# A change to a kernel

A Trainium2 kernel in Tile for eight cores. Each change is traced through the code before it is run; then its result is given, and at the end why.

## The inputs

From the reference program:

~~~python
kernel_name = 'mk_decoder_postln_d1_seqx_r8_86984d'
~~~

The reference program's inputs, by name, type and shape, before any split over the cores:

~~~text
x: bfloat16 [32, 56, 128]
ctx_768: bfloat16 [32, 1500, 96]
L0_attn_Wq: bfloat16 [16, 8, 128]
L0_attn_Wk: bfloat16 [4, 8, 128]
L0_attn_Wv: bfloat16 [4, 8, 128]
L0_attn_Wp: bfloat16 [128, 128]
L0_attn_bp: bfloat16 [128]
L0_xattn_Wq: bfloat16 [128, 512]
L0_xattn_Wk: bfloat16 [96, 512]
L0_xattn_Wv: bfloat16 [96, 512]
L0_xattn_Wo: bfloat16 [512, 128]
L0_xattn_bo: bfloat16 [128]
L0_ffn_gate_w: bfloat16 [128, 8]
L0_ffn_w_gate: bfloat16 [8, 128, 256]
L0_ffn_w_up: bfloat16 [8, 128, 256]
L0_ffn_w_down: bfloat16 [8, 256, 128]
L0_ffn_ws_gate: bfloat16 [128, 256]
L0_ffn_ws_up: bfloat16 [128, 256]
L0_ffn_ws_down: bfloat16 [256, 128]
~~~

## The kernel

This version passes the check below. Lines that stand in the diff are not repeated here, as marked.

~~~python
from concourse import mybir
from concourse.masks import make_identity
# ... lines 3 to 8 stand in the diff
NB, T, C = 4, 56, 128
NK, KP, KT, D = 1500, 125, 12, 96
HX = 8
QW = HX * T
EPS = 1e-5
def input_shard_spec():
    m = ("core_a", "core_b", "hbm")
    return {"x": (m, None, None), "ctx_768": (m, None, None)}
def kernel(tc, ins, outs):
# ... lines 18 to 24 stand in the diff
        pU = es.enter_context(tc.psum_pool(name="pU", bufs=2))
        pM = es.enter_context(tc.psum_pool(name="pM", bufs=2))
        def misc(dt=F32):
            return pM.tile([128, 512 if dt == F32 else 1024], dt, name="misc", tag="misc")
        def ubank(dt=F32):
# ... lines 30 to 35 stand in the diff
        wp_n = cst.tile([128, C], BF, name="wp_n")
        xwq = cst.tile([128, 512], BF, name="xwq")
        xwk = cst.tile([D, 512], BF, name="xwk")
        xwv = cst.tile([D, 512], BF, name="xwv")
        xwo = cst.tile([128, 4, C], BF, name="xwo")
        bcol = cst.tile([128, 2], BF, name="bcol")
        ctxn = cst.tile([KP, NB, KT, D + 1], BF, name="ctxn")
        wg = cst.tile([128, 9, 256], BF, name="wg")
# ... lines 44 to 81 stand in the diff
        nc.sync.dma_start(out=wg[:, 0:8, :], in_=ins["L0_ffn_w_gate"][:, :, :].rearrange("e h d -> h e d"))
        nc.sync.dma_start(out=wg[:, 8, :], in_=ins["L0_ffn_ws_gate"][:, :])
        nc.sync.dma_start(out=wu[:, 0:8, :], in_=ins["L0_ffn_w_up"][:, :, :].rearrange("e h d -> h e d"))
# ... lines 85 to 375 stand in the diff
            cc.remote_dma_broadcast_einops(evB[:], resB[:].rearrange("p i c -> p (i c)"), remote_sem=sb, repeat="R p f -> S p R f")
            cc.wait_inc(sa, 16, acquire=[evA[:]])
            cc.wait_inc(sb, 16, acquire=[evB[:]])
        nc.sync.dma_start(out=of[0:112], in_=evA[:, :, 0:C])
        nc.scalar.dma_start(out=of[112:168], in_=evA[0:T, :, C : 2 * C])
        nc.sync.dma_start(out=of[168:224], in_=evB[:])
~~~

## The check

Each version is built for the chip and then run in the instruction-level simulator with its race detector on. The run must end, and the outputs must be finite and agree with the reference within bounds. A version can fail by a data race, a semaphore race, a deadlock, NaN or inf, wrong values, a read of memory that it has not written, or a refusal by the build. The simulator fills memory that was never written with NaN and refuses most reads of bytes that still belong to an earlier tile. Tile gives a tile its slot at its first write; tiles of one tag take their slots in the order in which the code first writes them, while other ready work may be reordered; a deadlock over slots is found when the kernel is built. The race detector takes semaphore waits and drains, with what follows from them, as order. Queue order serves between TensorE's matmuls and transposes, except in the row-tile case below; on another engine it does not order a compute instruction's write after an earlier compute instruction's read, whatever the distance. It also counts as data races, when nothing orders them, two engines on one PSUM bank and 32-partition quadrant, reads included; two matmuls from different row tiles of one tiling mode into one bank and quadrant; and two Pool instructions in which different Q7 cores both read or both write the same 16 partitions, the cores being counted from each operand's start partition. A wait on an engine's compute instruction covers its earlier compute instructions. Most reads of SBUF or PSUM bytes last written under another tensor's name are refused, padding included.

## Change 1, to the kernel above

~~~diff
--- before.py
+++ after.py
@@ -3,6 +3,7 @@
 BF = mybir.dt.bfloat16
 HF = mybir.dt.float16
 F32 = mybir.dt.float32
+PF = mybir.dt.float32
 ACT = mybir.ActivationFunctionType
 ALU = mybir.AluOpType
 AX = mybir.AxisListType
@@ -18,7 +19,9 @@
     nc = tc.nc
     x_in, ctx_in, out = ins["x"], ins["ctx_768"], outs[0]
     from contextlib import ExitStack
-    with ExitStack() as es:
+    ET = mybir.EngineType
+    ENGS = {ET.PE, ET.Activation, ET.DVE, ET.Pool, ET.SP}
+    with ExitStack() as es, ExitStack() as es2:
         cst = es.enter_context(tc.sbuf_pool(name="cst", bufs=1))
         wk = es.enter_context(tc.sbuf_pool(name="wk", bufs=2))
         pS = es.enter_context(tc.psum_pool(name="pS", bufs=2))
@@ -30,6 +33,7 @@
             return pU.tile([128, 512 if dt == F32 else 1024], dt, name="U", tag="U")
         def big():
             return pS.tile([128, 2, 512], F32, name="big", tag="big")
+        es2.enter_context(tc.manual_schedule(engines=ENGS))
         xT = cst.tile([128, NB * T], BF, name="xT")
         wq_n = cst.tile([128, C], BF, name="wq_n")
         wkv_n = cst.tile([64, C], BF, name="wkv_n")
@@ -44,38 +48,55 @@
         wu = cst.tile([128, 9, 256], BF, name="wu")
         wd = cst.tile([128, 9, 2, C], BF, name="wd")
         gw = cst.tile([128, 8], BF, name="gw")
-        def load_ctx(b, eng):
-            eng.dma_start(out=ctxn[:, b, :, 0:D], in_=ctx_in[b].rearrange("(p t) d -> p t d", t=KT))
+        evA = cst.tile([112, 8, 2 * C], BF, name="evA")
+        evB = cst.tile([T, 8, C], BF, name="evB")
+        resA = cst.tile([112, 2, C], BF, name="resA")
+        resB = cst.tile([T, 1, C], BF, name="resB")
+        ones = cst.tile([128, 256], BF, name="ones")
+        warm = cst.tile([128, 8], F32, name="warm")
+        ident = cst.tile([128, 128], BF, name="ident")
+        caus = cst.tile([128, T], BF, name="caus")
+        id16 = cst.tile([128, 128], HF, name="id16")
+        Cm = cst.tile([128, 128], BF, name="Cm")
+        avg = cst.tile([128, 1], BF, name="avg")
+        wqT = cst.tile([128, 4, 4, 32], BF, name="wqT")
+        wkT = cst.tile([128, 4, 32], BF, name="wkT")
+        wvT = cst.tile([128, 32], BF, name="wvT")
+        kT = cst.tile([128, 2, 2, 64], HF, name="kT")
+        vr = cst.tile([128, 2, 4, 9], PF, name="vr")
+        mhalf = cst.tile([128, 1], F32, name="mhalf")
+        econ = cst.tile([128, 8], F32, name="econ")
         nc.scalar.dma_start(out=wq_n[:], in_=ins["L0_attn_Wq"][:, :, :].rearrange("h d c -> (h d) c"))
         nc.scalar.dma_start(out=wkv_n[0:32, :], in_=ins["L0_attn_Wk"][:, :, :].rearrange("h d c -> (h d) c"))
         nc.scalar.dma_start(out=wkv_n[32:64, :], in_=ins["L0_attn_Wv"][:, :, :].rearrange("h d c -> (h d) c"))
         nc.sync.dma_start_transpose(xT[:], x_in[:, :, :].rearrange("b q c -> (b q) c"))
-        warm = cst.tile([128, 8], F32, name="warm")
         nc.vector.memset(warm[:], 0.0)
-        nc.scalar.activation(warm[:, 0:4], warm[:, 4:8], ACT.Exp)
-        ident = cst.tile([128, 128], BF, name="ident")
-        make_identity(nc, ident[:])
-        ones = cst.tile([128, 512], BF, name="ones")
+        nc.vector.memset(ident[:], 0.0)
+        nc.vector.memset(caus[:], 0.0)
         nc.vector.memset(ones[:], 1.0)
         nc.vector.memset(ctxn[:, :, :, D : D + 1], 1.0)
-        load_ctx(0, nc.sync)
-        nc.sync.dma_start(out=xwq[:], in_=ins["L0_xattn_Wq"][:, :])
-        nc.sync.dma_start(out=xwk[:], in_=ins["L0_xattn_Wk"][:, :])
-        nc.sync.dma_start(out=wp_n[:], in_=ins["L0_attn_Wp"][:, :])
-        caus = cst.tile([128, T], BF, name="caus")
-        nc.vector.memset(caus[:], 0.0)
+        nc.scalar.activation(warm[:, 0:4], warm[:, 4:8], ACT.Exp)
+        nc.gpsimd.affine_select(out=ident[:], in_=ident[:], pattern=[[-1, 128]], compare_op=ALU.not_equal,
+                                fill=1.0, base=0, channel_multiplier=1)
         for b in range(2):
             nc.gpsimd.affine_select(
                 out=caus[64 * b : 64 * b + 64, :], in_=caus[64 * b : 64 * b + 64, :], pattern=[[1, T]],
                 compare_op=ALU.is_ge, fill=-1e30, base=0, channel_multiplier=-1)
-        nc.gpsimd.dma_start(out=bcol[:, 0:1], in_=ins["L0_attn_bp"][:].unsqueeze(1))
-        nc.gpsimd.dma_start(out=bcol[:, 1:2], in_=ins["L0_xattn_bo"][:].unsqueeze(1))
-        nc.gpsimd.dma_start(out=xwv[:], in_=ins["L0_xattn_Wv"][:, :])
-        nc.gpsimd.dma_start(out=xwo[:], in_=ins["L0_xattn_Wo"][:, :].rearrange("(j p) c -> p j c", p=128))
-        mhalf = cst.tile([128, 1], F32, name="mhalf")
         nc.gpsimd.memset(mhalf[:], -0.5)
-        econ = cst.tile([128, 8], F32, name="econ")
         nc.gpsimd.memset(econ[:], 2.718281828459045)
+        nc.gpsimd.memset(resA[:, 1, :], 0.0)
+        nc.gpsimd.memset(evA[0:1, 0, 0:2], 0.0)
+        nc.gpsimd.memset(evB[0:1, 0, 0:2], 0.0)
+        def load_ctx(b, eng):
+            eng.dma_start(out=ctxn[:, b, :, 0:D], in_=ctx_in[b].rearrange("(p t) d -> p t d", t=KT))
+        nc.sync.dma_start(out=wp_n[:], in_=ins["L0_attn_Wp"][:, :])
+        load_ctx(0, nc.sync)
+        nc.sync.dma_start(out=xwq[:], in_=ins["L0_xattn_Wq"][:, :])
+        nc.sync.dma_start(out=xwk[:], in_=ins["L0_xattn_Wk"][:, :])
+        nc.sync.dma_start(out=bcol[:, 0:1], in_=ins["L0_attn_bp"][:].unsqueeze(1))
+        nc.sync.dma_start(out=bcol[:, 1:2], in_=ins["L0_xattn_bo"][:].unsqueeze(1))
+        nc.sync.dma_start(out=xwo[:], in_=ins["L0_xattn_Wo"][:, :].rearrange("(j p) c -> p j c", p=128))
+        nc.sync.dma_start(out=xwv[:], in_=ins["L0_xattn_Wv"][:, :])
         for b in range(1, NB):
             load_ctx(b, nc.sync)
         nc.sync.dma_start(out=gw[:], in_=ins["L0_ffn_gate_w"][:, :])
@@ -85,291 +106,451 @@
         nc.sync.dma_start(out=wu[:, 8, :], in_=ins["L0_ffn_ws_up"][:, :])
         nc.sync.dma_start(out=wd[:, 0:8, :, :], in_=ins["L0_ffn_w_down"][:, :, :].rearrange("e (k p) h -> p e k h", p=128))
         nc.sync.dma_start(out=wd[:, 8, :, :], in_=ins["L0_ffn_ws_down"][:, :].rearrange("(k p) h -> p k h", p=128))
-        id16 = cst.tile([128, 128], HF, name="id16")
-        nc.vector.tensor_copy(id16[:], ident[:])
-        Cm = cst.tile([128, 128], BF, name="Cm")
-        nc.vector.tensor_scalar_add(Cm[:], ident[:], -1.0 / 128)
-        avg = cst.tile([128, 1], BF, name="avg")
+        nc.vector.memset(wqT[:], 0.0)
+        nc.vector.memset(wkT[:], 0.0)
+        nc.vector.memset(kT[:], 0.0)
+        nc.vector.memset(vr[:, :, :, 8:9], 1.0)
         nc.vector.memset(avg[:], 1.0 / 128)
-        wqT = cst.tile([128, 4, 4, 32], BF, name="wqT")
-        nc.vector.memset(wqT[:], 0.0)
-        wkT = cst.tile([128, 4, 32], BF, name="wkT")
-        nc.vector.memset(wkT[:], 0.0)
-        wvT = cst.tile([128, 32], BF, name="wvT")
-        kT = cst.tile([128, 2, 2, 64], HF, name="kT")
-        nc.vector.memset(kT[:], 0.0)
-        vr = cst.tile([128, 2, 4, 9], HF, name="vr")
-        nc.vector.memset(vr[:, :, :, 8:9], 1.0)
-        sel8 = cst.tile([8, 8, 128], BF, name="sel8")
-        pt = misc(BF)
-        nc.tensor.transpose(pt[:, 0:128], wq_n[:], ident[:])
-        nc.tensor.transpose(pt[:, 128:192], wkv_n[:], ident[0:64, 0:64])
-        nc.vector.tensor_copy(wqT[:, :, :, 0:8], pt[:, 0:128].rearrange("p (g h d) -> p h g d", g=4, h=4))
-        nc.scalar.copy(wkT[:, :, 0:8], pt[:, 128:160].rearrange("p (g d) -> p g d", g=4))
-        nc.scalar.copy(wvT[:], pt[:, 160:192])
-        def rstd(var, n):
-            ve = wk.tile([128, 1], F32, name="ve")
-            rs = wk.tile([128, 1], F32, name="rs")
-            nc.vector.tensor_scalar_add(ve[:n, :], var, EPS)
-            nc.gpsimd.tensor_tensor(rs[:n, :], ve[:n, :], mhalf[:n, :], op=ALU.pow)
-            return rs[:n, :]
-        def ln_t(po, n, bias, dst):
+        x1T = cst.tile([128, NB * T], HF, name="x1T")
+        qpT = cst.tile([D, NB, QW], HF, name="qpT")
+        M = cst.tile([128, HX, D], HF, name="M")
+        VO = cst.tile([D, HX, C], HF, name="VO")
+        WpC = cst.tile([64, 2, C], HF, name="WpC")
+        bias = cst.tile([128, 2], F32, name="bias")
+        ctxT = cst.tile([D, NB, KT, KP], BF, name="ctxT")
+        wt = cst.tile([128, 4, 3, 128], BF, name="wt")
+        x2T = cst.tile([128, NB, T], HF, name="x2T")
+        xw = cst.tile([128, 8, NB, T], HF, name="xw")
+        vcopy, acopy = nc.vector.tensor_copy, nc.scalar.copy
+        def dummies(n, w=256):
+            d = ubank()
+            for _ in range(n):
+                nc.tensor.matmul(d[:, 0:w], lhsT=ones[:, 0:128], rhs=ones[:, 0:w], start=True, stop=True)
+        def ln_t(po, n, bias, dst, fast):
             sq = wk.tile([128, 112], BF, name="sq")
-            nc.scalar.activation(sq[:, :n], po, ACT.Square, bias=bias)
             zb = wk.tile([128, 112], F32, name="zb")
-            nc.vector.tensor_scalar(zb[:, :n], po, bias, None, op0=ALU.add)
+            if fast:
+                nc.scalar.activation(sq[:, :n], po, ACT.Square, bias=bias)
+                nc.vector.tensor_scalar(zb[:, :n], po, bias, None, op0=ALU.add)
+            else:
+                nc.vector.tensor_scalar(zb[:, :n], po, bias, None, op0=ALU.add)
+                nc.vector.tensor_tensor(sq[:, :n], zb[:, :n], zb[:, :n], op=ALU.mult)
+            yield
             pv = misc()
             nc.tensor.matmul(pv[0:n, 0:1], lhsT=sq[:, :n], rhs=avg[:], start=True, stop=True)
             ve = wk.tile([128, 1], F32, name="ve")
             rs = wk.tile([128, 1], HF, name="rs16")
             nc.vector.tensor_scalar_add(ve[:n, :], pv[0:n, 0:1], EPS)
             nc.gpsimd.tensor_tensor(rs[:n, :], ve[:n, :], mhalf[:n, :], op=ALU.pow)
+            yield
+            yield
             pb = misc()
             nc.tensor.matmul(pb[:, 0:n], lhsT=rs[:n, :].to_broadcast([n, 128]), rhs=id16[0:n, 0:n], start=True, stop=True)
             nc.vector.tensor_tensor(dst, zb[:, :n], pb[:, 0:n], op=ALU.mult)
+            yield
         def layernorm(ps, dst, n):
             st = wk.tile([128, 6], F32, name="st")
             ag = wk.tile([128, 2], F32, name="ag")
+            ve = wk.tile([128, 1], F32, name="ve")
+            rs = wk.tile([128, 1], F32, name="rs")
             nc.vector.bn_stats(st[:n, :], ps)
             nc.vector.bn_aggr(ag[:n, :], st[:n, :])
-            rs = rstd(ag[:n, 1:2], n)
-            nc.vector.tensor_scalar(dst, ps, ag[:n, 0:1], rs, op0=ALU.subtract, op1=ALU.mult)
-        x1T = cst.tile([128, NB * T], HF, name="x1T")
-        qpT = cst.tile([D, NB, QW], HF, name="qpT")
-        M = cst.tile([128, HX, D], HF, name="M")
-        VO = cst.tile([D, HX, C], HF, name="VO")
-        WpC = cst.tile([64, 2, C], HF, name="WpC")
-        bias = cst.tile([128, 2], F32, name="bias")
-        def selfattn_scores(i):
+            nc.vector.tensor_scalar_add(ve[:n, :], ag[:n, 1:2], EPS)
+            nc.gpsimd.tensor_tensor(rs[:n, :], ve[:n, :], mhalf[:n, :], op=ALU.pow)
+            nc.vector.tensor_scalar(dst, ps, ag[:n, 0:1], rs[:n, :], op0=ALU.subtract, op1=ALU.mult)
+        def masks(S):
+            for g2 in range(2):
+                for b in range(2):
+                    nc.tensor.matmul(S[64 * b : 64 * b + 64, g2, 0:224], lhsT=ident[:, 64 * b : 64 * b + 64], rhs=caus[:].unsqueeze(1).to_broadcast([128, 4, T]), start=True, stop=False)
+        def qkv(i, alloc):
             xTi = xT[:, 112 * i : 112 * i + 112]
-            pq = misc()
+            pq = alloc()
             for h in range(4):
                 nc.tensor.matmul(pq[:, 112 * h : 112 * h + 112], lhsT=wqT[:, h, :, :].rearrange("p g d -> p (g d)"), rhs=xTi, start=True, stop=True)
-            pk = misc()
+            pk = alloc()
             nc.tensor.matmul(pk[:, 0:112], lhsT=wkT[:].rearrange("p g d -> p (g d)"), rhs=xTi, start=True, stop=True)
             for b in range(2):
                 nc.tensor.matmul(pk[64 * b : 64 * b + T, 128:160], lhsT=xT[:, 112 * i + T * b : 112 * i + T * b + T], rhs=wvT[:], start=True, stop=True)
+            return pq, pk
+        def qkv_copy(i, pq, pk, second):
             qT = wk.tile([128, 4, 112], HF, name="qT")
-            nc.vector.tensor_copy(qT[:, 0:2, :].rearrange("p h n -> p (h n)"), pq[:, 0:224])
-            nc.scalar.copy(qT[:, 2:4, :].rearrange("p h n -> p (h n)"), pq[:, 224:448])
-            nc.vector.tensor_copy(kT[:, i, :, 0:T], pk[:, 0:112].rearrange("p (b q) -> p b q", b=2))
+            vcopy(qT[:, 0:2, :].rearrange("p h n -> p (h n)"), pq[:, 0:224])
+            second(qT[:, 2:4, :].rearrange("p h n -> p (h n)"), pq[:, 224:448])
+            vcopy(kT[:, i, :, 0:T], pk[:, 0:112].rearrange("p (b q) -> p b q", b=2))
             for b in range(2):
                 r = slice(64 * b, 64 * b + T)
-                nc.vector.tensor_copy(vr[r, i, :, 0:8], pk[r, 128:160].rearrange("p (g d) -> p g d", g=4))
-            P = wk.tile([128, 4, 224], BF, name="P")
-            for gp in range(2):
-                S = big()
-                for g2 in range(2):
-                    for b in range(2):
-                        nc.tensor.matmul(S[64 * b : 64 * b + 64, g2, 0:224], lhsT=ident[:, 64 * b : 64 * b + 64], rhs=caus[:].unsqueeze(1).to_broadcast([128, 4, T]), start=True, stop=False)
-                for g2 in range(2):
-                    g = 2 * gp + g2
-                    r = slice(32 * g, 32 * g + 32)
-                    for b in range(2):
-                        nc.tensor.matmul(S[64 * b : 64 * b + 64, g2, 0:224], lhsT=kT[r, i, b, :], rhs=qT[r, :, T * b : T * b + T], start=False, stop=True, tile_position=(32 * g, 64 * b))
-                nc.scalar.activation(P[:, 2 * gp : 2 * gp + 2, :], S[:, :, 0:224], ACT.Exp, scale=8 ** -0.5)
-            return P
-        def selfattn_out(i, P):
-            nd = big()
-            for j in range(8):
+                second(vr[r, i, :, 0:8], pk[r, 128:160].rearrange("p (g d) -> p g d", g=4))
+            return qT
+        def qk(i, gp, S, qT):
+            for g2 in range(2):
+                g = 2 * gp + g2
+                r = slice(32 * g, 32 * g + 32)
+                for b in range(2):
+                    nc.tensor.matmul(S[64 * b : 64 * b + 64, g2, 0:224], lhsT=kT[r, i, b, :], rhs=qT[r, :, T * b : T * b + T], start=False, stop=True, tile_position=(32 * g, 64 * b))
+        def sexp(P, gp, S):
+            nc.scalar.activation(P[:, 2 * gp : 2 * gp + 2, :], S[:, :, 0:224], ACT.Exp, scale=8 ** -0.5)
+        def pv(i, P, nd, js):
+            for j in js:
                 for b in range(2):
                     r = slice(64 * b, 64 * b + T)
                     nc.tensor.matmul(nd[0:112, b, 9 * j : 9 * j + 9], lhsT=P[r, j // 2, 112 * (j % 2) : 112 * (j % 2) + 112], rhs=vr[r, i, j // 2, :], start=True, stop=True)
+        def selfout(i, nd, fast):
             ndv = nd[0:112, :, 0:72].rearrange("p b (j d) -> p b j d", d=9)
             rd = wk.tile([112, 2, 8], F32, name="rd")
             Z = wk.tile([112, 2, 8, 8], HF, name="Z")
             nc.vector.reciprocal(rd[:], ndv[:, :, :, 8])
             nc.vector.tensor_tensor(Z[:], ndv[:, :, :, 0:8], rd[:].unsqueeze(3).to_broadcast([112, 2, 8, 8]), op=ALU.mult)
+            yield
             pz = misc(HF)
             for b in range(2):
                 nc.tensor.transpose(pz[0:64, 112 * b : 112 * b + 112], Z[:, b, :, :].rearrange("p j d -> p (j d)"), id16[0:112, 0:112])
             ZT = wk.tile([64, 2, 2, T], HF, name="ZT")
-            nc.vector.tensor_copy(ZT[:].rearrange("p h b q -> p b h q"), pz[0:64, 0:224].rearrange("p (b h q) -> p b h q", b=2, h=2))
+            vcopy(ZT[:].rearrange("p h b q -> p b h q"), pz[0:64, 0:224].rearrange("p (b h q) -> p b h q", b=2, h=2))
+            yield
             po = misc()
             nc.tensor.matmul(po[:, 0:112], lhsT=Cm[:], rhs=xT[:, 112 * i : 112 * i + 112], start=True, stop=False)
             for h2 in range(2):
                 nc.tensor.matmul(po[:, 0:112], lhsT=WpC[:, h2, :], rhs=ZT[:, h2, :, :].rearrange("p b q -> p (b q)"), start=False, stop=(h2 == 1))
-            ln_t(po[:, 0:112], 112, bias[:, 0:1], x1T[:, 112 * i : 112 * i + 112])
+            yield from ln_t(po[:, 0:112], 112, bias[:, 0:1], x1T[:, 112 * i : 112 * i + 112], fast)
+        wp_r = cst.tile([128, 2, 8, 8], BF, name="wp_r")
         def wp_weights():
-            p = misc()
-            wp_r = cst.tile([128, 2, 8, 8], BF, name="wp_r")
-            nc.vector.tensor_copy(wp_r[:], wp_n[:].rearrange("c (j t d) -> c t j d", t=2, d=8))
+            p = ubank()
+            vcopy(wp_r[:], wp_n[:].rearrange("c (j t d) -> c t j d", t=2, d=8))
             for h2 in range(2):
                 nc.tensor.matmul(p[0:64, C * h2 : C * h2 + C], lhsT=wp_r[:, h2, :, :].rearrange("p j d -> p (j d)"), rhs=Cm[:], start=True, stop=True)
             nc.tensor.matmul(p[:, 256:258], lhsT=Cm[:], rhs=bcol[:], start=True, stop=True)
-            nc.vector.tensor_copy(WpC[:].rearrange("p a c -> p (a c)"), p[0:64, 0:256])
-            nc.vector.tensor_copy(bias[:], p[:, 256:258])
-        def qproj(i):
-            qp = big()
+            return p
+        def wp_copy(p):
+            vcopy(WpC[:].rearrange("p a c -> p (a c)"), p[0:64, 0:256])
+            vcopy(bias[:], p[:, 256:258])
+        def qproj_mm(i, qp):
             for h in range(HX):
                 nc.tensor.matmul(qp[0:D, h // 4, 112 * (h % 4) : 112 * (h % 4) + 112], lhsT=M[:, h, :], rhs=x1T[:, 112 * i : 112 * i + 112], start=True, stop=True)
-            for b in range(2):
-                for j in range(2):
-                    src = qp[0:D, j, 0:448].rearrange("p (h b q) -> p h b q", h=4, b=2)[:, :, b, :]
-                    dst = qpT[:, 2 * i + b, 224 * j : 224 * j + 224].rearrange("p (h q) -> p h q", h=4)
-                    (nc.scalar.copy if j else nc.vector.tensor_copy)(dst, src)
-        ctxT = cst.tile([D, NB, KT, KP], BF, name="ctxT")
-        def ctx_transpose(b):
+        def qproj_copy(i, b, j, qp, eng):
+            src = qp[0:D, j, 0:448].rearrange("p (h b q) -> p h b q", h=4, b=2)[:, :, b, :]
+            dst = qpT[:, 2 * i + b, 224 * j : 224 * j + 224].rearrange("p (h q) -> p h q", h=4)
+            eng(dst, src)
+        def qproj1():
+            for j in range(2):
+                p = misc()
+                for h in range(4):
+                    nc.tensor.matmul(p[0:D, 112 * h : 112 * h + 112], lhsT=M[:, 4 * j + h, :], rhs=x1T[:, 112:224], start=True, stop=True)
+                for b in range(2):
+                    src = p[0:D, 0:448].rearrange("p (h b q) -> p h b q", h=4, b=2)[:, :, b, :]
+                    vcopy(qpT[:, 2 + b, 224 * j : 224 * j + 224].rearrange("p (h q) -> p h q", h=4), src)
+                yield
+        def ctx_tr(b, h, alloc, eng):
+            p = alloc(BF)
+            pv = p[:, 0:768].rearrange("p (t k) -> p t k", k=128)
+            for t in range(6):
+                nc.tensor.transpose(pv[0:D, t, 0:KP], ctxn[:, b, 6 * h + t, 0:D], ident[0:KP, 0:KP])
+            eng(ctxT[:, b, 6 * h : 6 * h + 6, :], pv[0:D, :, 0:KP])
+        def ctx_gen(b):
             for h in range(2):
                 p = misc(BF)
                 pv = p[:, 0:768].rearrange("p (t k) -> p t k", k=128)
                 for t in range(6):
                     nc.tensor.transpose(pv[0:D, t, 0:KP], ctxn[:, b, 6 * h + t, 0:D], ident[0:KP, 0:KP])
-                nc.vector.tensor_copy(ctxT[:, b, 6 * h : 6 * h + 6, :], pv[0:D, :, 0:KP])
-        wt = cst.tile([128, 4, 3, 128], BF, name="wt")
-        def xw_transpose(k, w, n, eng):
-            p = ubank(BF)
+                    if t == 2:
+                        yield
+                vcopy(ctxT[:, b, 6 * h : 6 * h + 6, :], pv[0:D, :, 0:KP])
+                yield
+        def xw_tr(k, w, n, eng, alloc):
+            p = alloc(BF)
             for j in range(4):
                 nc.tensor.transpose(p[:, 128 * j : 128 * j + n], w[0:n, 128 * j : 128 * j + 128], ident[0:n, 0:n])
             eng(wt[:, :, k, 0:n], p[:, 0:512].rearrange("p (j c) -> p j c", j=4)[:, :, 0:n])
-        def m_weights():
-            xw_transpose(0, xwq, 128, nc.scalar.copy)
-            xw_transpose(1, xwk, D, nc.vector.tensor_copy)
-            for t in range(2):
-                pm = ubank()
-                r = slice(64 * t, 64 * t + 64)
-                for j in range(4):
-                    nc.tensor.matmul(pm[:, D * j : D * j + D], lhsT=wt[r, j, 0, :], rhs=wt[r, j, 1, 0:D], start=True, stop=True)
-                (nc.scalar.copy if t else nc.vector.tensor_copy)(M[:].rearrange("p (j t) d -> p t j d", t=2)[:, t], pm[:, 0 : 4 * D].rearrange("p (j d) -> p j d", j=4))
-        def vo_weights():
+        def m_half(t, eng, alloc):
+            pm = alloc()
+            r = slice(64 * t, 64 * t + 64)
+            for j in range(4):
+                nc.tensor.matmul(pm[:, D * j : D * j + D], lhsT=wt[r, j, 0, :], rhs=wt[r, j, 1, 0:D], start=True, stop=True)
+            eng(M[:].rearrange("p (j t) d -> p t j d", t=2)[:, t], pm[:, 0 : 4 * D].rearrange("p (j d) -> p j d", j=4))
+        def vo_gen():
             ws = wk.tile([128, 4], F32, name="ws")
             nc.vector.reduce_sum(ws[:], xwo[:], axis=AX.X)
             nc.vector.tensor_scalar(ws[:], ws[:], 1.0 / C, None, op0=ALU.mult)
             xwoC = cst.tile([128, 4, C], HF, name="xwoC")
+            yield
             nc.vector.tensor_tensor(xwoC[:], xwo[:], ws[:].unsqueeze(2).to_broadcast([128, 4, C]), op=ALU.subtract)
-            xw_transpose(2, xwv, D, nc.vector.tensor_copy)
+            xw_tr(2, xwv, D, vcopy, misc)
+            yield
             for t in range(2):
-                pv = ubank()
+                p = misc()
                 r = slice(64 * t, 64 * t + 64)
                 for j in range(4):
-                    nc.tensor.matmul(pv[0:D, C * j : C * j + C], lhsT=wt[r, j, 2, 0:D], rhs=xwoC[r, j, :], start=True, stop=True)
-                nc.vector.tensor_copy(VO[:].rearrange("p (j t) d -> p t j d", t=2)[:, t], pv[0:D, :].rearrange("p (j d) -> p j d", j=4))
-        x2T = cst.tile([128, NB, T], HF, name="x2T")
-        def cross(b):
-            U = ubank()
-            for t2 in range(KT // 2):
-                S = big()
-                for k in range(2):
-                    nc.tensor.matmul(S[0:KP, k, 0:QW], lhsT=ctxT[:, b, 2 * t2 + k, :], rhs=qpT[:, b, :], start=True, stop=True)
-                P = wk.tile([KP, 2, QW], BF, name="Px", bufs=4)
-                nc.scalar.activation(P[:], S[0:KP, :, 0:QW], ACT.Exp, scale=64 ** -0.5)
-                for k in range(2):
-                    t = 2 * t2 + k
-                    for j in range(4):
-                        nc.tensor.matmul(U[0:112, 97 * j : 97 * j + 97], lhsT=P[:, k, 112 * j : 112 * j + 112], rhs=ctxn[:, b, t, :], start=(t == 0 and j == 0), stop=(t == KT - 1), skip_group_check=True)
-            return U
-        def cross_out(b, U):
+                    nc.tensor.matmul(p[0:D, C * j : C * j + C], lhsT=wt[r, j, 2, 0:D], rhs=xwoC[r, j, :], start=True, stop=True)
+                vcopy(VO[:].rearrange("p (j t) d -> p t j d", t=2)[:, t], p[0:D, :].rearrange("p (j d) -> p j d", j=4))
+                yield
+        def cross_out(b, U, fast):
             Uv = U[0:112, 0:388].rearrange("p (j d) -> p j d", d=97)
             rd = wk.tile([112, 4], F32, name="rdx")
             nc.vector.reciprocal(rd[:], Uv[:, :, 96])
             Un = wk.tile([112, 4, D], HF, name="Un")
             nc.vector.tensor_tensor(Un[:], Uv[:, :, 0:D], rd[:].unsqueeze(2).to_broadcast([112, 4, D]), op=ALU.mult)
+            yield
+            yield
             pu = misc(HF)
             for j in range(4):
                 nc.tensor.transpose(pu[0:D, 112 * j : 112 * j + 112], Un[:, j, :], id16[0:112, 0:112])
             UT = wk.tile([D, QW], HF, name="UT")
-            nc.vector.tensor_copy(UT[:], pu[0:D, 0:QW])
+            vcopy(UT[:], pu[0:D, 0:QW])
+            yield
             po = misc()
             nc.tensor.matmul(po[:, 0:T], lhsT=id16[:], rhs=x1T[:, T * b : T * b + T], start=True, stop=False)
             for h in range(HX):
                 nc.tensor.matmul(po[:, 0:T], lhsT=VO[:, h, :], rhs=UT[:, T * h : T * h + T], start=False, stop=(h == HX - 1))
-            ln_t(po[:, 0:T], T, bias[:, 1:2], x2T[:, b, :])
-        xw = cst.tile([128, 8, NB, T], HF, name="xw")
-        def router(b):
+            yield from ln_t(po[:, 0:T], T, bias[:, 1:2], x2T[:, b, :], fast)
+        def router(b, fast):
             x2b = x2T[:, b, :]
             pl = misc()
             nc.tensor.matmul(pl[0:T, 0:8], lhsT=x2b, rhs=gw[:], start=True, stop=True)
-            lg = wk.tile([T, 8], F32, name="lg")
-            nc.vector.tensor_copy(lg[:], pl[0:T, 0:8])
             mx = wk.tile([T, 8], F32, name="mx")
-            nc.vector.max(mx[:], lg[:])
+            nc.vector.max(mx[:], pl[0:T, 0:8])
             sh = wk.tile([T, 8], F32, name="sh")
-            nc.vector.tensor_scalar(sh[:], lg[:], mx[:, 0:1], None, op0=ALU.subtract)
+            nc.vector.tensor_scalar(sh[:], pl[0:T, 0:8], mx[:, 0:1], None, op0=ALU.subtract)
+            mk = wk.tile([T, 8], F32, name="mk")
+            nc.vector.tensor_scalar(mk[:], pl[0:T, 0:8], mx[:, 1:2], None, op0=ALU.is_ge)
             e = wk.tile([T, 8], F32, name="e")
-            nc.gpsimd.tensor_tensor(e[:], econ[0:T, :], sh[:], op=ALU.pow)
             s8 = wk.tile([T, 1], F32, name="s8")
-            nc.vector.reduce_sum(s8[:], e[:], axis=AX.X)
+            if fast:
+                th = wk.tile([T, 8], F32, name="th")
+                nc.scalar.activation(th[:], sh[:], ACT.Tanh, scale=0.5)
+                yield
+                dt_ = wk.tile([T, 8], F32, name="dt_")
+                nc.vector.tensor_scalar(dt_[:], th[:], -1.0, 1.0, op0=ALU.mult, op1=ALU.add)
+                nc.vector.reciprocal(dt_[:], dt_[:])
+                nc.vector.scalar_tensor_tensor(e[:], th[:], 1.0, dt_[:], op0=ALU.add, op1=ALU.mult, accum_out=s8[:])
+            else:
+                nc.gpsimd.tensor_tensor(e[:], econ[0:T, :], sh[:], op=ALU.pow)
+                yield
+                yield
+                yield
+                nc.vector.reduce_sum(s8[:], e[:], axis=AX.X)
             em = wk.tile([T, 8], F32, name="em")
             s2 = wk.tile([T, 1], F32, name="s2")
-            nc.vector.scalar_tensor_tensor(em[:], lg[:], mx[:, 1:2], e[:], op0=ALU.is_ge, op1=ALU.mult, accum_out=s2[:])
+            nc.vector.scalar_tensor_tensor(em[:], mk[:], 1.0, e[:], op0=ALU.mult, op1=ALU.mult, accum_out=s2[:])
             dn = wk.tile([T, 1], F32, name="dn")
             nc.vector.scalar_tensor_tensor(dn[:], s8[:], 1e-20, s2[:], op0=ALU.mult, op1=ALU.add)
             rc = wk.tile([T, 1], F32, name="rc")
             nc.vector.reciprocal(rc[:], dn[:])
             w = wk.tile([T, 8], HF, name="w")
             nc.vector.tensor_scalar(w[:], em[:], rc[:], None, op0=ALU.mult)
-            pw = misc(HF)
-            nc.tensor.transpose(pw[0:8, 0:T], w[:], id16[0:T, 0:T])
-            wT = wk.tile([8, T], HF, name="wT")
-            nc.vector.tensor_copy(wT[:], pw[0:8, 0:T])
+            yield
+            yield
             pb = misc()
             for e_ in range(8):
-                nc.tensor.matmul(pb[:, T * e_ : T * e_ + T], lhsT=sel8[:, e_, :], rhs=wT[:], start=True, stop=True)
+                nc.tensor.matmul(pb[:, T * e_ : T * e_ + T], lhsT=w[:, e_ : e_ + 1].to_broadcast([T, 128]), rhs=id16[0:T, 0:T], start=True, stop=True)
             nc.vector.tensor_tensor(
                 xw[:, :, b, :], pb[:, 0:QW].rearrange("p (e q) -> p e q", e=8),
                 x2b.unsqueeze(1).to_broadcast([128, 8, T]), op=ALU.mult)
-        def ffn(b0, b1, every, cc_tag):
+            yield
+        def post(b, U, fast=False):
+            yield from cross_out(b, U, fast)
+            yield from router(b, fast)
+        ORDER = [8, 0, 1, 2, 3, 4, 5, 6, 7]
+        def gates(b0, b1, sgs):
             n = (b1 - b0) * T
             x2f = x2T[:, b0:b1, :].rearrange("p b q -> p (b q)")
-            tiles = [(o, min(112, n - o)) for o in range(0, n, 112)]
-            sgs = {}
-            order = [8, 0, 1, 2, 3, 4, 5, 6, 7]
             for p in range(5):
-                es_ = order[2 * p : 2 * p + 2]
+                es_ = ORDER[2 * p : 2 * p + 2]
                 G = big()
                 for i, e in enumerate(es_):
                     for k in range(2):
                         nc.tensor.matmul(G[:, i, n * k : n * k + n], lhsT=wg[:, e, 128 * k : 128 * k + 128], rhs=x2f, start=True, stop=True)
-                sg = wk.tile([128, 2, 2 * n], BF, name=f"sg{cc_tag}", bufs=5)
+                sg = wk.tile([128, 2, 2 * n], BF, name=f"sg{b0}", bufs=5)
                 m = len(es_)
                 nc.scalar.activation(sg[:, 0:m, :], G[:, 0:m, 0 : 2 * n], ACT.Silu)
                 for i, e in enumerate(es_):
                     sgs[e] = sg[:, i, :]
-            y = ubank()
-            for i, (o, w) in enumerate(tiles):
+                yield
+        def tiles_of(n):
+            return [(o, min(112, n - o)) for o in range(0, n, 112)]
+        def resid(b0, b1, y):
+            n = (b1 - b0) * T
+            x2f = x2T[:, b0:b1, :].rearrange("p b q -> p (b q)")
+            for i, (o, w) in enumerate(tiles_of(n)):
                 nc.tensor.matmul(y[0:w, C * i : C * i + C], lhsT=x2f[:, o : o + w], rhs=ident[:], start=(i == 0), stop=False, skip_group_check=True)
-            for e in order:
+        def experts(b0, b1, sgs, y):
+            n = (b1 - b0) * T
+            x2f = x2T[:, b0:b1, :].rearrange("p b q -> p (b q)")
+            prev = None
+            def down(hid, e):
+                for k in range(2):
+                    for i, (o, w) in enumerate(tiles_of(n)):
+                        nc.tensor.matmul(y[0:w, C * i : C * i + C], lhsT=hid[:, k, o : o + w], rhs=wd[:, e, k, :], start=False, stop=(e == 7 and k == 1), skip_group_check=True)
+            for e in ORDER:
                 u = misc()
                 xe = x2f if e == 8 else xw[:, e, b0:b1, :].rearrange("p b q -> p (b q)")
                 for k in range(2):
                     nc.tensor.matmul(u[:, n * k : n * k + n], lhsT=wu[:, e, 128 * k : 128 * k + 128], rhs=xe, start=True, stop=True)
-                hid = wk.tile([128, 2, n], HF, name=f"hid{cc_tag}", bufs=3)
+                hid = wk.tile([128, 2, n], HF, name=f"hid{b0}", bufs=3)
                 nc.vector.tensor_tensor(hid[:].rearrange("p k n -> p (k n)"), u[:, 0 : 2 * n], sgs[e], op=ALU.mult)
-                for k in range(2):
-                    for i, (o, w) in enumerate(tiles):
-                        nc.tensor.matmul(y[0:w, C * i : C * i + C], lhsT=hid[:, k, o : o + w], rhs=wd[:, e, k, :], start=False, stop=(e == 7 and k == 1), skip_group_check=True)
-            for i, (o, w) in enumerate(tiles):
-                layernorm(y[0:w, C * i : C * i + C], every[0:w, i, :], w)
-        P0 = selfattn_scores(0)
-        wp_weights()
-        selfattn_out(0, P0)
-        m_weights()
-        ctx_transpose(0)
-        qproj(0)
-        P1 = selfattn_scores(1)
-        selfattn_out(1, P1)
-        ctx_transpose(1)
-        vo_weights()
-        nc.gpsimd.memset(sel8[:], 0.0)
-        nc.gpsimd.affine_select(out=sel8[:], in_=sel8[:], pattern=[[1, 8], [0, 128]],
-                                compare_op=ALU.not_equal, fill=1.0, base=0, channel_multiplier=-1)
-        for b in range(NB):
-            U = cross(b)
-            if b == 0:
-                qproj(1)
-                ctx_transpose(2)
-                ctx_transpose(3)
-            cross_out(b, U)
-            router(b)
-        resA = cst.tile([112, 2, C], BF, name="resA")
-        resB = cst.tile([T, 1, C], BF, name="resB")
-        nc.gpsimd.memset(resA[:, 1, :], 0.0)
-        ffn(0, 3, resA, "A")
-        ffn(3, 4, resB, "B")
-        evA = cst.tile([112, 8, 2 * C], BF, name="evA")
-        evB = cst.tile([T, 8, C], BF, name="evB")
+                if prev:
+                    down(*prev)
+                prev = (hid, e)
+                yield
+            down(*prev)
+            yield
+        def drive(*gens):
+            gens = [g for g in gens]
+            while gens:
+                for g in list(gens):
+                    if next(g, "end") == "end":
+                        gens.remove(g)
+        dummies(9)
+        pt = misc(BF)
+        nc.tensor.transpose(pt[:, 0:128], wq_n[:], ident[:])
+        vcopy(wqT[:, :, :, 0:8], pt[:, 0:128].rearrange("p (g h d) -> p h g d", g=4, h=4))
+        SA, SB = big(), big()
+        masks(SA)
+        nc.tensor.transpose(pt[:, 128:192], wkv_n[:], ident[0:64, 0:64])
+        acopy(wkT[:, :, 0:8], pt[:, 128:160].rearrange("p (g d) -> p g d", g=4))
+        acopy(wvT[:], pt[:, 160:192])
+        nc.vector.tensor_scalar_add(Cm[:], ident[:], -1.0 / 128)
+        vcopy(id16[:], ident[:])
+        pq, pk = qkv(0, misc)
+        qT0 = qkv_copy(0, pq, pk, acopy)
+        masks(SB)
+        P0 = wk.tile([128, 4, 224], PF, name="P")
+        qk(0, 0, SA, qT0)
+        sexp(P0, 0, SA)
+        qk(0, 1, SB, qT0)
+        sexp(P0, 1, SB)
+        pq, pk = qkv(1, ubank)
+        qT1 = qkv_copy(1, pq, pk, vcopy)
+        nd = big()
+        pv(0, P0, nd, range(0, 4))
+        wpp = wp_weights()
+        pv(0, P0, nd, range(4, 8))
+        g0 = selfout(0, nd, True)
+        next(g0)
+        wp_copy(wpp)
+        xw_tr(0, xwq, 128, acopy, ubank)
+        next(g0)
+        xw_tr(1, xwk, D, acopy, ubank)
+        next(g0)
+        SA1 = big()
+        masks(SA1)
+        qk(1, 0, SA1, qT1)
+        P1 = wk.tile([128, 4, 224], PF, name="P")
+        sexp(P1, 0, SA1)
+        next(g0)
+        m_half(0, vcopy, ubank)
+        m_half(1, acopy, ubank)
+        ctx_tr(0, 0, ubank, vcopy)
+        SB1 = big()
+        masks(SB1)
+        qk(1, 1, SB1, qT1)
+        drive(g0)
+        qp = big()
+        qproj_mm(0, qp)
+        qproj_copy(0, 0, 0, qp, vcopy)
+        qproj_copy(0, 0, 1, qp, acopy)
+        sexp(P1, 1, SB1)
+        ctx_tr(0, 1, ubank, vcopy)
+        qproj_copy(0, 1, 0, qp, vcopy)
+        qproj_copy(0, 1, 1, qp, vcopy)
+        Us, Ps, Ss = {}, {}, {}
+        NS = NB * KT // 2
+        def emit_S(s):
+            b, t2 = divmod(s, KT // 2)
+            S = big()
+            for k in range(2):
+                nc.tensor.matmul(S[0:KP, k, 0:QW], lhsT=ctxT[:, b, 2 * t2 + k, :], rhs=qpT[:, b, :], start=True, stop=True)
+            Ss[s] = S
+        def emit_exp(s):
+            P = wk.tile([KP, 2, QW], BF, name="Px", bufs=4)
+            nc.scalar.activation(P[:], Ss.pop(s)[0:KP, :, 0:QW], ACT.Exp, scale=64 ** -0.5)
+            Ps[s] = P
+        def emit_U(s):
+            b, t2 = divmod(s, KT // 2)
+            if t2 == 0:
+                Us[b] = ubank()
+            U, P = Us[b], Ps.pop(s)
+            for k in range(2):
+                t = 2 * t2 + k
+                for j in range(4):
+                    nc.tensor.matmul(U[0:112, 97 * j : 97 * j + 97], lhsT=P[:, k, 112 * j : 112 * j + 112], rhs=ctxn[:, b, t, :], start=(t == 0 and j == 0), stop=(t == KT - 1), skip_group_check=True)
+        def pair1():
+            nd1 = misc(), misc()
+            for j in range(8):
+                for b in range(2):
+                    r = slice(64 * b, 64 * b + T)
+                    nc.tensor.matmul(nd1[b][0:112, 9 * j : 9 * j + 9], lhsT=P1[r, j // 2, 112 * (j % 2) : 112 * (j % 2) + 112], rhs=vr[r, 1, j // 2, :], start=True, stop=True)
+            yield
+            rd = wk.tile([112, 2, 8], F32, name="rd")
+            Z = wk.tile([112, 2, 8, 8], HF, name="Z")
+            for b in range(2):
+                ndv = nd1[b][0:112, 0:72].rearrange("p (j d) -> p j d", d=9)
+                nc.vector.reciprocal(rd[:, b], ndv[:, :, 8])
+                nc.vector.tensor_tensor(Z[:, b], ndv[:, :, 0:8], rd[:, b].unsqueeze(2).to_broadcast([112, 8, 8]), op=ALU.mult)
+            yield
+            pz = misc(HF)
+            for b in range(2):
+                nc.tensor.transpose(pz[0:64, 112 * b : 112 * b + 112], Z[:, b, :, :].rearrange("p j d -> p (j d)"), id16[0:112, 0:112])
+            ZT = wk.tile([64, 2, 2, T], HF, name="ZT")
+            vcopy(ZT[:].rearrange("p h b q -> p b h q"), pz[0:64, 0:224].rearrange("p (b h q) -> p b h q", b=2, h=2))
+            yield
+            po = misc()
+            nc.tensor.matmul(po[:, 0:112], lhsT=Cm[:], rhs=xT[:, 112:224], start=True, stop=False)
+            for h2 in range(2):
+                nc.tensor.matmul(po[:, 0:112], lhsT=WpC[:, h2, :], rhs=ZT[:, h2, :, :].rearrange("p b q -> p (b q)"), start=False, stop=(h2 == 1))
+            yield from ln_t(po[:, 0:112], 112, bias[:, 0:1], x1T[:, 112:224], False)
+        def fill_early():
+            yield from ctx_gen(1)
+            yield from pair1()
+            yield from vo_gen()
+            yield from qproj1()
+            yield from ctx_gen(2)
+            yield from ctx_gen(3)
+        fillers = [fill_early()]
+        def step():
+            if fillers and next(fillers[0], "end") == "end":
+                fillers.pop(0)
+        emit_S(0)
+        emit_exp(0)
+        for s in range(NS):
+            if s + 1 < NS:
+                emit_S(s + 1)
+                emit_exp(s + 1)
+            step()
+            emit_U(s)
+            if s % 6 == 5 and s != NS - 1:
+                fillers.append(post(s // 6, Us[s // 6]))
+            step()
+        while fillers:
+            step()
+        sgA, sgB = {}, {}
+        gA = gates(0, 3, sgA)
+        p3 = post(3, Us[3], True)
+        next(p3)
+        next(gA)
+        next(p3)
+        next(gA)
+        next(p3)
+        next(gA)
+        next(p3)
+        next(gA)
+        yA, yB = ubank(), None
+        resid(0, 3, yA)
+        xA = experts(0, 3, sgA, yA)
+        for _ in range(10):
+            next(xA, 0)
+            next(p3, 0)
+            next(gA, 0)
+        drive(p3)
+        drive(gates(3, 4, sgB))
+        drive(xA)
+        for i, (o, w) in enumerate(tiles_of(168)):
+            layernorm(yA[0:w, C * i : C * i + C], resA[0:w, i, :], w)
+        yB = ubank()
+        resid(3, 4, yB)
+        drive(experts(3, 4, sgB, yB))
+        layernorm(yB[0:T, 0:C], resB[:, 0, :], T)
         grp = [list(range(8))]
         of = out[:, :, :].flatten().rearrange("(r t c) -> t r c", r=8, c=C)
+        es2.close()
         with tc.collective(replica_groups=grp, shared_outs=[evA[:], evB[:]], sems=2) as cc:
             sa, sb = cc.sems
             cc.remote_dma_broadcast_einops(evA[:], resA[:].rearrange("p i c -> p (i c)"), remote_sem=sa, repeat="R p f -> S p R f")
~~~

### Trace

1. Hunks in order.
- H1 adds `PF`, which is float32.
- H2 adds `ENGS` (PE, Activation, DVE, Pool, SP) and a second exit stack.
- H3 enters `tc.manual_schedule(engines=ENGS)`, which lasts until `es2.close()` just before the collective.
- H4 moves the constant tiles up, replaces `make_identity` with a memset and an `affine_select`, adds memsets of corners of `evA` and `evB`, moves loads from the Pool queue to SP, and makes `vr` float32.
- H5 turns the compute functions into generators over the PSUM tags `big` (2 slots of two banks), `U` (2 of one bank) and `misc` (2 of one bank). It makes `P` float32, removes `sel8`, rewrites the router, and drives everything by `step()`.

2. New operands. `pv` multiplies `P` (F32) by `vr` (F32), so both operands are float32, and the output columns `9 * j : 9 * j + 9` fit in a bank. Column 8 of `vr` comes from the memset of 1.0 and columns 0:8 from `second(vr[r, i, :, 0:8], ...)`. The router's `lhsT=w[:, e_ : e_ + 1].to_broadcast([T, 128])` with `id16[0:T, 0:T]` is fp16 on both sides; it gives w[q, e] on every partition, as `sel8` did. Nothing is illegal here.

3. Is `ident` right? It is zeroed on DVE, then Pool fills 1.0 where `p - j` is zero, since `not_equal` keeps the rest. `id16` and `Cm` are derived after that. Closed by the `affine_select` line.

4. Router values. In the fast path, `(1+tanh(x/2))/(1-tanh(x/2))` equals exp(x), with x at most 0, so the denominator is at least 1. `mk * e` equals the old `is_ge` product. The readers of `pl` are all DVE and follow the one matmul. Values agree.

5. Slots of `big` at the start. `SA`, `SB`; `nd` needs `SA`, whose Exp stands above it. `SA1` needs `SB`, whose Exp stands above. `SB1` needs `nd`, read in the first `next(g0)`. `qp` needs `SA1`, whose `sexp(P1, 0, SA1)` stands above. `emit_S(0)` needs `SB1`, whose `sexp(P1, 1, SB1)` stands above. In the loop `emit_S(s + 1)` needs the slot of S(s-1), whose Exp was written one trip earlier. No cycle.

6. Slots of `U` before the loop. `dummies`, then `pq`, `pk`, `wpp`, two `xw_tr`, two `m_half`, two `ctx_tr`. Each third tile reuses one whose copy is already written; for example, the second `xw_tr` takes the slot of `wpp`, which `wp_copy` has read. No cycle.

7. The cross loop holds `U` tiles for long: `if t2 == 0: Us[b] = ubank()`, so `Us[0]` at s=0, `Us[1]` at s=6, `Us[2]` at s=12, `Us[3]` at s=18. Only two slots exist, and the fillers take `misc`. When are `Us[0]` and `Us[1]` read? Only in the first call of their `post`, by the reciprocal and the `Un` multiply. That depends on the step count.

8. Count of `fill_early`. `ctx_gen` yields 2 per half, so 4, and three of them give 12. `pair1` yields 3 times, plus 4 in `ln_t`, so 7. `vo_gen` yields 4, `qproj1` 2. The sum is 25, and one more call returns "end", so 26 calls. Each trip s makes steps 2s+1 (before `emit_U`) and 2s+2 (after it). Step 26 is thus the last step of s=12. Although `post(0, ...)` is appended at s=5, its first call is step 27, at s=13.

9. Data order of the fillers. `qproj1` ends by step 17 (s=8), and `ctx_gen(2)` by step 21 (s=10). `emit_S(12)` is written at s=11. `ctx_gen(1)` ends at s=1, and `emit_S(6)` is at s=5. These reads find written bytes.

10. `Us[2]` at s=12. `emit_U(12)` on PE needs the slot of `Us[0]`, whose DVE readers are written at step 27, later in the code. Does this close a cycle? Between `emit_U(12)` and step 27 the only step is 26, which merely returns. DVE's earlier work depends only on PE instructions above `emit_U(12)`, so DVE can reach the reciprocal while PE waits. No cycle with per-engine order.

11. Count of `post(0)`. `cross_out` yields 3 times plus 4 in `ln_t`; the slow `router` yields 3, then 2, then 1. That is 13 yields and an end call, so steps 27 to 40. Call 13 issues the eight `pb` matmuls and then the `xw` multiply; it is step 39, the first step of s=19. `post(1)` starts at step 41, the first step of s=20.

12. `Us[3]` at s=18. `emit_U(18)` stands between steps 37 and 38. Its first matmul needs a free `U` slot: `Us[1]` or `Us[2]`. `Us[2]` is read even later, so `Us[1]` is needed. Its release needs the DVE reciprocal of step 41. On DVE that instruction follows the `xw` multiply of step 39, which reads `pb`. The PE matmuls writing that `pb` stand at s=19, after `emit_U(18)` in PE order.

13. The chain therefore runs: PE `emit_U(18)` waits for DVE step 41, DVE step 41 stands behind DVE step 39, and DVE step 39 waits for PE matmuls behind `emit_U(18)`. Can reordering break it? The region is entered with `tc.manual_schedule(engines=ENGS)`, and PE and DVE are both in `ENGS`; taken at its name, each keeps the code's order. The Trainium skill also says MATMULs start and complete in program order, and only LDWEIGHTS is pulled ahead. So nothing lets the later `pb` matmuls pass.

14. Remaining places. `yA` reuses a `U` slot whose `post` reads come earlier, in `while fillers: step()` or the first `next(p3)`. `misc` tiles are read within the call that writes them, apart from the two `nd1` tiles, read one step later with no other `misc` allocation between. `sgA` has 5 tiles in 5 slots. The memsets of `evA` and `evB` write corners before the collective; the collective itself is unchanged.

15. Weighing. Types, values and first writes hold. The slot cycle at `emit_U(18)` is fixed by the step counts and occurs on every schedule that keeps PE and DVE order. It is met when the kernel is built, before any numbers exist. The one uncertainty is whether the manual schedule really pins both engines. The forecast is a deadlock over the two `U` slots.

Verdict before the run: it deadlocks (chance of passing: 10 in 100).

### Result

The version deadlocked.

~~~text
concourse.bass_interp.DeadlockException: Deadlock detected!
Tile U_827 (needed by I-828, InstMatmult from kernel.py::474) is waiting for a slot of tag 'U' (without tag= or offset=, a tile's tag is its name) of pool 'pU' (bufs=2); all of that tag's slots are held by U_556, U_693.
If the tiles on a line above must be live at the same time, raise bufs= for their tag or give some of them another tag.
Core 0, ins I-829, InstMatmult from kernel.py::474 deadlocked waiting for instruction I-828, InstMatmult from kernel.py::474 to start in instruction I-829
Core 0, ins I-830, InstMatmult from kernel.py::474 deadlocked waiting for instruction I-828, InstMatmult from kernel.py::474 to start in instruction I-830
Core 0, ins I-832, InstMatmult from kernel.py::474 deadlocked waiting for instruction I-830, InstMatmult from kernels/tile_own_2
~~~

## Trying a fix

Step 12 of the trace found it. Recounting instructions between `U` tiles fits U_556, U_693 and U_827 as `Us[1]`, `Us[2]` and `Us[3]`, with I-828 the first matmul of `emit_U(18)`. A repair can place the reads of `Us[1]` above it; the message is cut.

~~~diff
--- before.py
+++ after.py
@@ -518,5 +518,7 @@
             emit_U(s)
             if s % 6 == 5 and s != NS - 1:
-                fillers.append(post(s // 6, Us[s // 6]))
+                g = post(s // 6, Us[s // 6])
+                next(g)
+                fillers.append(g)
             step()
         while fillers:
~~~

The reciprocal and `Un` multiply of each `Us[b]` now stand at s=5, 11 and 17, right after its last matmul, so `emit_U(12)` and `emit_U(18)` find a free slot. The early call takes no `misc` tile. The third `Un`, at s=17, reuses the first one's slot, whose transposes stand at step 28, s=13. The remaining risk is a numeric fault or race that the deadlock hid, since nothing has yet been simulated. Chance of passing: 77 in 100.

The patched version passed the check.

The run confirms that the early `next(g)` frees the `U` slots in time and that no second fault stood behind the deadlock; the version was not run on a chip. In the forecast, "each `Us[b]`" is too wide: s=5, 11 and 17 cover `Us[0]` to `Us[2]`, while `Us[3]` is read in the first `next(p3)`. The patch cures the fault. It gives up some freedom on DVE, whose later filler work now stands behind reads that wait for `emit_U(s)`.

## Why change 1 failed

A `U` tile gives its slot back when its last reader is done, so with two slots, the second tile still held and a fixed order per engine, no reader of the first tile may stand behind work that needs instructions which follow the third tile's first write on that write's engine. The order comes from `manual_schedule`, the delay from the single list `fillers`. Before the change `cross_out(b, U)` was written after the matmuls of its own `U` and before the next `cross(b)`, so no third `U` was written ahead of these reads.

On a chip. The build stops while the instructions are being ordered, so no program exists and nothing reaches a chip.

The trace in hindsight. Steps 11 to 13 decided it, and their counts hold.

Step 1 is false in "drives everything by `step()`": `step()` advances only the fillers of the cross loop, while the opening and the tail run by straight code, `next` and `drive`. Step 5 is false in "whose Exp was written one trip earlier": `emit_exp(s + 1)` stands beside `emit_S(s + 1)`, so the Exp of S(s-1) is written in trip s-2, or before the loop for S(0). It still stands above `emit_S(s + 1)`, so "No cycle" holds.

Step 6 is false in "Each third tile reuses one whose copy is already written" for `pk`: it takes the slot of the tile of `dummies(9)`, which is never copied. That tile has no reader to wait for, so "No cycle" holds there too.

Step 14 is false in "`misc` tiles are read within the call that writes them, apart from the two `nd1` tiles". `ctx_gen` yields at `t == 2`, so its tile is written over two calls and read in the second. In the opening, `qkv(0, misc)` writes `pq` and `pk`, and `qkv_copy` reads them. No `misc` allocation comes between in either case. The patched version keeps this, since the early first call of `post` takes no `misc` tile.

Step 13 took the pinning of both engines from the name `manual_schedule`. The deadlock itself answers the doubt for both: had DVE been free to take the reciprocal of `post(1)` early, or PE the `pb` matmuls, the slot of `Us[1]` would have come free.

To carry over. When side work is fed to a fixed-order schedule through one list of generators, count the step at which each long-held tile is read and compare it with the place where the later tile that needs its slot is first written. Then check whether the reader stands, on its own engine, behind work that needs instructions which follow that write on the writing engine.
